# A change to a kernel

A Trainium2 kernel in raw Bass. Each change is traced through the code before it is run; then its result is given, and at the end why.

## The reference

~~~python
import numpy as np
import jax
import jax.numpy as jnp
def _softmax(x, axis=-1):
    return jax.nn.softmax(x, axis=axis)
def _gelu(x):
    return jax.nn.gelu(x, approximate=True)
def _silu(x):
    return jax.nn.silu(x)
def _sigmoid(x):
    return jax.nn.sigmoid(x)
def _layernorm(x, axis=-1, eps=1e-05):
    m = jnp.mean(x, axis=axis, keepdims=True)
    v = jnp.var(x, axis=axis, keepdims=True)
    return (x - m) / jnp.sqrt(v + eps)
def _scatter_add(tgt, idx, src, axis=0):
    return tgt.at[idx].add(src)
def _segment_sum(src, seg, n):
    return jax.ops.segment_sum(src, seg, n)
kernel_name = 'mk_rec_standalone_d1_rec_r8_078547'
def setup_inputs(seed: int=0):
    np.random.seed(seed)
    _w = jnp.asarray
    def _rec_inputs():
        import jax
        import jax.numpy as jnp
        _rk = jax.random.key(seed)
        r_inputs = -4.11716e-05 + 1 * jax.random.normal(jax.random.fold_in(_rk, 1), (2048, 64, 256), jnp.float32)
        return r_inputs
    r_inputs = _rec_inputs()
    def _L0_rec_setup():
        import jax, jax.numpy as jnp
        import numpy as np
        B, N, D = (1024, 64, 256)
        key = jax.random.key(seed)
        inputs = jax.random.normal(key, (B, N, D), dtype=jnp.float32)
        return {'inputs': inputs}
    _L0_rec_all = _L0_rec_setup()
    _L0_rec_in = {k: v for k, v in _L0_rec_all.items() if k in ()}
    del _L0_rec_all
    return {'r_inputs': r_inputs}
def reference(r_inputs):
    import jax
    import jax.numpy as jnp
    def _L0_rec_ref(inputs):
        import jax, jax.numpy as jnp
        import numpy as np
        B, N, D = (1024, 64, 256)
        Z = jnp.einsum('bnd,bmd->bnm', inputs, inputs)
        n = inputs.shape[1]
        li, lj = jnp.tril_indices(n, k=-1)
        return Z[:, li, lj]
    y = _L0_rec_ref(r_inputs)
    return y
_drawn_inputs = setup_inputs
def setup_inputs(seed=0):
    import zlib
    import numpy as np
    out = dict(_drawn_inputs(seed))
    spreads = {}
    factors = {}
    for name, (base, spread) in spreads.items():
        noise = np.random.default_rng([zlib.crc32(name.encode()), seed]).standard_normal(out[name].shape)
        drawn = base * np.exp(spread * noise) if base else spread * noise
        out[name] = jnp.asarray(drawn.astype(out[name].dtype))
    for name, factor in factors.items():
        out[name] = (out[name] * factor).astype(out[name].dtype)
    return out
~~~

## The kernel

This version passes the check below.

~~~python
from contextlib import ExitStack
import concourse.bass as bass
from concourse import mybir
F32 = mybir.dt.float32
PARTS = 128
HALF = PARTS // 2
BLOCK = 32
QUADRANTS = PARTS // BLOCK
SIDES = 2
def first_column(i):
    return i * (i - 1) // 2
def gram_lower_triangle(nc: bass.Bass, x: bass.AP, y: bass.AP):
    BATCHES, ROWS, DIM = x.shape
    PACKED = y.shape[1]
    JOINED = 8
    PAIR = 2
    PAIRS = JOINED // PAIR
    CHUNKS = DIM // BLOCK
    SLOTS = BLOCK * JOINED // ROWS // SIDES
    PER_SIDE = QUADRANTS * SLOTS
    TILE = SIDES * PER_SIDE
    TILES = BATCHES // TILE
    IN_RING = 8
    LATE = {4: 0, 5: 1}
    ARRAY_TILES = QUADRANTS * SIDES
    LAP = 3
    LAPS = -(-TILES // LAP)
    BLANK = LAPS * LAP - TILES
    SET_TILES = (2, 1)
    SETS = len(SET_TILES)
    BANKS = 4
    GROUP_TILES = 8
    GROUP = GROUP_TILES * TILE
    GROUPS = TILES // GROUP_TILES
    KEPT = GROUP // SIDES
    RUNS = KEPT // BLOCK
    KEPT_RING = 3
    PIECES = 4
    LONG_PIECES = PIECES // 2
    PIECE = ROWS // PIECES
    PIECE_LAG = GROUP_TILES + 3
    PACK_LAG = 2 * PIECE_LAG + 1
    STORES = SIDES * 16
    x_joined = x.rearrange("b (i r) d -> (b i) (r d)", r=JOINED)
    with ExitStack() as stack:
        def sbuf(name, shape):
            return stack.enter_context(nc.sbuf_tensor(name, shape, F32))
        def semaphore(name):
            return stack.enter_context(nc.semaphore(name))
        x_in = sbuf("x_in", [PARTS, IN_RING, JOINED * DIM])
        x_turned = sbuf("x_turned", [PARTS, LAP, CHUNKS, SLOTS, SIDES, ROWS])
        products = sbuf("products", [PARTS, KEPT_RING, ROWS, KEPT])
        row_halves = sbuf("row_halves", [PARTS, ROWS, RUNS, BLOCK])
        packed_rows = sbuf("packed_rows", [PARTS, 2, RUNS, PACKED])
        bank_sets = [stack.enter_context(nc.psum_tensor(f"bank_set{s}", [PARTS, BANKS, 8, ROWS], F32))
                     for s in range(SETS)]
        loaded = [semaphore(f"loaded{k}") for k in range(IN_RING)]
        turned = [semaphore(f"turned{j}") for j in range(LAP)]
        kept = [semaphore(f"set_kept{s}") for s in range(SETS)]
        tile_multiplied = [semaphore(f"tile_multiplied{j}") for j in range(LAP)]
        rows_turned = semaphore("rows_turned")
        packed_home = semaphore("packed_home")
        packed_across = semaphore("packed_across")
        last_carried = semaphore("last_carried")
        last_packed = semaphore("last_packed")
        stored = [semaphore(f"stored{b}") for b in range(2)]
        block = stack.enter_context(nc.Block())
        def place(t):
            return divmod(t + BLANK, LAP)
        def set_of(j):
            return (0, j) if j < SET_TILES[0] else (1, j - SET_TILES[0])
        def piece_rows(piece):
            return slice(ROWS - (piece + 1) * PIECE, ROWS - piece * PIECE)
        def wait_packed_free(engine, group):
            if group >= 2:
                engine.wait_ge(stored[group % 2], group // 2 * STORES)
        def pack_short(copy, group, i):
            at = first_column(i)
            return copy(packed_rows[:, group % 2, :, at:at + i], row_halves[:, i, :, 0:i])
        def pack_long_pair(copy, group, i):
            at = first_column(i)
            two = packed_rows[:, group % 2, :, at:at + 2 * i].rearrange("p h (w c) -> p h w c", w=2)
            return copy(two[:, :, :, 0:BLOCK], row_halves[:, i:i + 2].rearrange("p w h j -> p h w j"))
        def carry_across(copy, group, i, side):
            first, at = side * HALF, first_column(i)
            return copy(packed_rows[first:first + BLOCK, group % 2, :, at + BLOCK:at + i],
                        row_halves[first + BLOCK:first + HALF, i, :, 0:i - BLOCK])
        def store(engine, group, columns):
            rows = y[group * GROUP:(group + 1) * GROUP, columns].rearrange("(h q s) c -> s q h c", h=RUNS, s=SIDES)
            for side in range(SIDES):
                engine.dma_start(rows[side],
                                 packed_rows[side * HALF:side * HALF + BLOCK, group % 2, :, columns]).then_inc(
                    stored[group % 2], 16)
        @block.sync
        def _(sync):
            def load(t):
                k = t % IN_RING
                if t >= IN_RING:
                    lap, j = place(t - IN_RING)
                    sync.wait_ge(turned[j], (lap + 1) * LAP)
                elif t in LATE:
                    lap, j = place(LATE[t])
                    sync.wait_ge(tile_multiplied[j], (lap + 1) * ARRAY_TILES)
                sync.dma_start(x_in[:, k], x_joined[t * PARTS:(t + 1) * PARTS]).then_inc(loaded[k], 16)
            for t in range(TILES):
                load(t)
            group, long_rows = GROUPS - 1, first_column(BLOCK)
            sync.wait_ge(packed_home, group * PIECES + LONG_PIECES)
            sync.wait_ge(packed_across, (group + 1) * LONG_PIECES)
            sync.wait_ge(last_carried, 1)
            store(sync, group, slice(long_rows, PACKED))
            sync.wait_ge(packed_home, GROUPS * PIECES - 1)
            sync.wait_ge(last_packed, 1)
            store(sync, group, slice(0, long_rows))
            for b in range(2):
                groups = (GROUPS - b + 1) // 2
                sync.wait_ge(stored[b], (groups + (1 if group % 2 == b else 0)) * STORES)
        @block.gpsimd
        def _(pool):
            pool.sem_inc(kept[1], LAP)
            for j in range(BLANK):
                nc.gpsimd.memset(x_turned[:, j, CHUNKS // 2:CHUNKS], 0.0).then_inc(turned[j], LAP - 1)
            for group in range(GROUPS):
                last_group = group == GROUPS - 1
                wait_packed_free(pool, group)
                for piece in range(LONG_PIECES):
                    pool.wait_ge(rows_turned, group * PIECES + piece + 1)
                    rows = piece_rows(piece)
                    for i in range(max(BLOCK + 1, rows.start), rows.stop):
                        for side in range(1 if last_group else SIDES):
                            last = carry_across(nc.gpsimd.tensor_copy, group, i, side)
                    last.then_inc(packed_across, 1)
            pool.wait_ge(packed_across, GROUPS * LONG_PIECES)
            pool.wait_ge(rows_turned, GROUPS * PIECES)
            rows = piece_rows(PIECES - 1)
            for i in range(1, rows.stop):
                last = pack_short(nc.gpsimd.tensor_copy, GROUPS - 1, i)
            last.then_inc(last_packed, 1)
        @block.vector
        def _(dve):
            def turn(t):
                k, (lap, j) = t % IN_RING, place(t)
                dve.wait_ge(loaded[k], (t // IN_RING + 1) * 16)
                if lap > 0:
                    dve.wait_ge(tile_multiplied[j], lap * ARRAY_TILES)
                nc.vector.transpose(
                    x_turned[:, j].rearrange("p c b s (h u n v) -> p u v (c b s h) n", h=ROWS // BLOCK, u=PAIRS, v=PAIR),
                    x_in[:, k]).then_inc(turned[j], LAP)
            def turn_rows(n):
                group, piece = divmod(n, PIECES)
                rows = piece_rows(piece)
                if piece == 0:
                    lap, j = place((group + 1) * GROUP_TILES - 1)
                    s = set_of(j)[0]
                    dve.wait_ge(kept[s], (lap + 1 + s) * LAP)
                if group > 0:
                    dve.wait_ge(packed_home, n - PIECES + 1)
                    if piece < LONG_PIECES:
                        dve.wait_ge(packed_across, (group - 1) * LONG_PIECES + piece + 1)
                nc.vector.transpose(
                    row_halves[:, rows].rearrange("p i h (n u v) -> p (i h) u n v", u=PAIRS, v=PAIR),
                    products[:, group % KEPT_RING, rows, :].rearrange("p i (h q) -> p (i h) q", q=BLOCK)).then_inc(
                    rows_turned, 1)
            for j in range(BLANK):
                nc.vector.memset(x_turned[:, j, 0:CHUNKS // 2], 0.0).then_inc(turned[j], 1)
            turned_rows = 0
            for t in range(TILES):
                turn(t)
                if t >= PIECE_LAG and (t - PIECE_LAG) % 2 == 0:
                    turn_rows(turned_rows)
                    turned_rows += 1
            for n in range(turned_rows, GROUPS * PIECES):
                turn_rows(n)
            wait_packed_free(dve, GROUPS - 1)
            dve.wait_ge(rows_turned, (GROUPS - 1) * PIECES + LONG_PIECES)
            for i in range(BLOCK + 1, ROWS):
                last = carry_across(nc.vector.tensor_copy, GROUPS - 1, i, 1)
            last.then_inc(last_carried, 1)
        @block.tensor
        def _(pe):
            def multiply(j, step):
                pe.wait_ge(turned[j], step)
                s, in_set = set_of(j)
                for slot in range(SLOTS):
                    at = in_set * SLOTS + slot
                    for c in range(CHUNKS):
                        if in_set == SET_TILES[s] - 1 and slot == SLOTS - 1 and c == CHUNKS - 2:
                            pe.wait_ge(kept[1 - s], step)
                        for g in range(QUADRANTS):
                            for side in range(SIDES):
                                rows = x_turned[g * BLOCK:(g + 1) * BLOCK, j, c, slot, side]
                                done = nc.tensor.matmul(
                                    bank_sets[s][side * HALF:(side + 1) * HALF, g, at, :].rearrange(
                                        "r (n u v) -> r u n v", u=PAIRS, v=PAIR),
                                    rows,
                                    rows.rearrange("d (h u e) -> d u h e", h=ROWS // BLOCK, u=PAIRS),
                                    start=c == 0, stop=c == CHUNKS - 1)
                                if c == CHUNKS - 1 and slot == SLOTS - 1:
                                    done.then_inc(tile_multiplied[j], 1)
            with pe.Fori(LAP, (LAPS + 1) * LAP, LAP) as step:
                for j in range(LAP):
                    multiply(j, step)
        @block.scalar
        def _(act):
            def keep(lap, s):
                j = SET_TILES[0] * s
                act.wait_ge(tile_multiplied[j + SET_TILES[s] - 1], (lap + 1) * ARRAY_TILES)
                begin = lap * LAP + j - BLANK
                t, end = max(0, begin), begin + SET_TILES[s]
                while t < end:
                    group, in_group = divmod(t, GROUP_TILES)
                    count = min(end - t, GROUP_TILES - in_group)
                    if group >= KEPT_RING and in_group == 0:
                        act.wait_ge(rows_turned, (group - KEPT_RING + 1) * PIECES)
                    last = nc.scalar.copy(
                        products[:, group % KEPT_RING, :, in_group * PER_SIDE:(in_group + count) * PER_SIDE].rearrange(
                            "p i (m g b) -> p i m g b", g=QUADRANTS, b=SLOTS),
                        bank_sets[s][:, :, (t - begin) * SLOTS:(t - begin + count) * SLOTS, :].rearrange(
                            "p g (m b) i -> p i m g b", b=SLOTS))
                    t += count
                last.then_inc(kept[s], LAP)
            def pack(n):
                group, quarter = divmod(n, PIECES * 4)
                piece, quarter = divmod(quarter, 4)
                if piece == 0 and quarter == 0:
                    wait_packed_free(act, group)
                if quarter == 0:
                    act.wait_ge(rows_turned, group * PIECES + piece + 1)
                first = piece_rows(piece).start + quarter * (PIECE // 4)
                for i in range(max(1, first), first + PIECE // 4):
                    if i < BLOCK:
                        last = pack_short(nc.scalar.copy, group, i)
                    elif i % 2 == 0:
                        last = pack_long_pair(nc.scalar.copy, group, i)
                if quarter == 3:
                    last.then_inc(packed_home, 1)
            def store_whole(group):
                act.wait_ge(packed_home, (group + 1) * PIECES)
                act.wait_ge(packed_across, (group + 1) * LONG_PIECES)
                store(act, group, slice(0, PACKED))
            n = 0
            stores = 0
            for lap in range(LAPS):
                for s in range(SETS):
                    keep(lap, s)
                    if n >= (stores + 1) * PIECES * 4:
                        store_whole(stores)
                        stores += 1
                    while n + PACK_LAG < (lap * LAP + (SET_TILES[0] if s == 0 else LAP) - BLANK) * 2:
                        pack(n)
                        n += 1
            for n in range(n, (GROUPS * PIECES - 1) * 4):
                if n == (GROUPS - 1) * PIECES * 4:
                    store_whole(GROUPS - 2)
                pack(n)
def kernel(r_inputs):
    import numpy as np
    from concourse import bacc
    from concourse.bass_utils import run_bass_kernel_spmd
    x = np.ascontiguousarray(r_inputs)
    batches, rows, _ = x.shape
    nc = bacc.Bacc("TRN2", target_bir_lowering=False, num_devices=1)
    x_dram = nc.dram_tensor("x_dram", x.shape, F32, kind="ExternalInput").ap()
    y_dram = nc.dram_tensor("y_dram", (batches, rows * (rows - 1) // 2), F32, kind="ExternalOutput").ap()
    gram_lower_triangle(nc, x_dram, y_dram)
    result = run_bass_kernel_spmd(nc, [{"x_dram": x}], core_ids=[0])
    return result.results[0]["y_dram"]
~~~

## The check

Each version is built for the chip and then run in the instruction-level simulator with its race detector on. The run must end, and the outputs must be finite and agree with the reference within bounds. A version can fail by a data race, a semaphore race, a deadlock, NaN or inf, wrong values, a read of memory that it has not written, or a refusal by the build. The simulator fills memory that was never written with NaN and refuses most reads of bytes that still belong to an earlier tile.

## Change 1, to the kernel above

~~~diff
--- before.py
+++ after.py
@@ -21,7 +21,7 @@
     TILE = SIDES * PER_SIDE
     TILES = BATCHES // TILE
     IN_RING = 8
-    LATE = {4: 0, 5: 1}
+    LATE, LANDED = 4, 15
     ARRAY_TILES = QUADRANTS * SIDES
     LAP = 3
     LAPS = -(-TILES // LAP)
@@ -98,9 +98,11 @@
                 if t >= IN_RING:
                     lap, j = place(t - IN_RING)
                     sync.wait_ge(turned[j], (lap + 1) * LAP)
-                elif t in LATE:
-                    lap, j = place(LATE[t])
+                elif t == LATE:
+                    lap, j = place(0)
                     sync.wait_ge(tile_multiplied[j], (lap + 1) * ARRAY_TILES)
+                elif t == LATE + 1:
+                    sync.wait_ge(loaded[LATE], LANDED)
                 sync.dma_start(x_in[:, k], x_joined[t * PARTS:(t + 1) * PARTS]).then_inc(loaded[k], 16)
             for t in range(TILES):
                 load(t)
~~~

### Trace

1. Hunks.
   - Hunk 1 replaces the dict `LATE = {4: 0, 5: 1}` by `LATE, LANDED = 4, 15`. It touches constants only.
   - Hunk 2, first branch: load 4 now waits through `t == LATE` and `place(0)` on `tile_multiplied[j]`.
   - Hunk 2, second branch: load 5 drops its wait on `tile_multiplied` of tile 1 and takes `sync.wait_ge(loaded[LATE], LANDED)`, which is `loaded[4] >= 15`. The destination `x_in[:, 5]`, the source rows and the increment of 16 are unchanged.

2. Numbers. `SLOTS = 32*8//64//2 = 2`, `PER_SIDE = 8`, `TILE = 16`, `TILES = 128`, `LAPS = 43`, `BLANK = 1`. Names: the only reader of `LATE` was `load`, and the new code uses it as an integer in `t == LATE`, `LATE + 1` and `loaded[LATE]`. No `t in LATE` is left, so no type error arises.

3. Load 4. `place(0) = divmod(1, 3) = (0, 1)`, so the wait is `tile_multiplied[1] >= 8`. The old dict gave the same value for key 4, so this branch behaves identically.

4. Can load 4's wait hang? Tile 0 needs load 0 and `turn(0)`, which adds 3 to `turned[1]`. In the first trip, j=0 needs `turned[0] >= 3`: the memsets add 1 on vector and 2 on gpsimd. Then j=1 needs `turned[1] >= 3` and `kept[1] >= 3`, the latter given by `pool.sem_inc(kept[1], LAP)`. Its eight last matmuls each add 1 to `tile_multiplied[1]`. Nothing there needs load 4 or 5.

5. Load 5. Sync has already issued load 4, whose `.then_inc(loaded[k], 16)` targets `loaded[4]`. That count must end at 16, so 15 is reached and passed. The wait cannot hang.

6. Does 15 mean the data of load 4 has landed? By the Trainium skill's DMA page, only the full 16 does. Load 4 has 128 partitions on both sides, so k=16, and at 15 one engine's share may be outstanding. Who consumes tile 4? `turn(4)` has its own `dve.wait_ge(loaded[k], (t // IN_RING + 1) * 16)`, that is 16. Sync reads nothing of `x_in[:, 4]` after its partial wait, and load 5 writes `x_in[:, 5]`, a different slot. An unfinished share of load 4 therefore cannot hurt load 5.

7. Did the removed wait protect any bytes? Slot 5 is first written by load 5 and first read by `turn(5)`, which waits `loaded[5] >= 16`. Tile 1's operands and product live in `x_turned` and PSUM, neither of which sync writes. The old wait only paced the queue.

8. Later loads: load 8 waits `turned[1] >= 3` for tile 0. Load 12 reuses slot 4 and waits `turned[2] >= 6`, since `place(4) = (1, 2)`. Load 13 reuses slot 5 with `place(5) = (2, 0)`, so `turned[0] >= 9`. Load 127 reuses slot 7 after tile 119: `place(119) = (40, 0)`, so `turned[0] >= 123`. Each depends directly on the transpose that read the slot, so none leaned on tile 1's multiplication.

9. Can different increments of `loaded[4]` meet the wait for 15? The next DMA on that semaphore is load 12, issued on the same sync stream after the wait, and also after `turn(4)` saw 16. Only load 4 can satisfy it. The hazard the skill describes, two DMAs in flight sharing a semaphore, is absent. Within load 4 any fifteen of sixteen engine completions can satisfy 15; a detector that treats these as separate producers could object. One that treats the DMA's increment as a single event of 16 sees one producer. The printed lines do not settle that model, so this stays the risk.

10. Semaphore resets: none is cleared in the printed code. The final waits on `packed_home`, `packed_across`, `last_carried`, `last_packed` and `stored` are untouched. The stores touch `packed_rows` and `y`, whose orders never used `tile_multiplied` through sync.

11. Build: the added wait is an ordinary immediate wait on a semaphore already created by `loaded = [...]`. No operand, shape or space changes.

12. Weighing. No data race, hang or unwritten read follows. The riskiest new element is the partial count `loaded[4] >= 15`. It is harmless to data because `turn(4)` waits for the full 16 and load 5 uses a fresh slot; its single producing DMA keeps different DMAs from meeting it. The forecast is a pass, with a semaphore-race report over the partial count as the main alternative.

Verdict before the run: it passes the check (chance of passing: 66 in 100).

### Result

The version failed with a semaphore race.

~~~text
SemaphoreRace: SP (I-59) waits for semaphore $104 loaded4 >= 15, which can be met part-way through SP (I-57) (incremented it to 16): on hardware the wait may pass before all of it has landed.
~~~

## Trying a fix

Step 9 of the trace named this fault: I-57 is load 4, whose increment takes `loaded4` to 16, and I-59 is load 5's wait for `LANDED`, 15, a count inside that one increment. The repair must supply a count that only the whole load meets: 16, set where `LANDED` is defined.

~~~diff
--- before.py
+++ after.py
@@ -22,5 +22,5 @@
     TILES = BATCHES // TILE
     IN_RING = 8
-    LATE, LANDED = 4, 15
+    LATE, LANDED = 4, 16
     ARRAY_TILES = QUADRANTS * SIDES
     LAP = 3
~~~

With `LANDED` at 16 the wait is met only when load 4 has raised `loaded[4]` in full, so no part-way value satisfies it. Load 4 waits only for tile 0's products, which need neither load 4 nor load 5, so no hang arises. Load 12, the next increment of `loaded[4]`, is issued by sync after this wait. The remaining risk is an order that the removed wait on tile 1 had given; every slot reuse keeps its own wait on `turned`. Chance of passing: 93 in 100.

The patched version passed the check.

The run confirms that 16 clears the race report and that the check finds no second fault behind it; the patched version was not run on a chip. The patch cures the fault and keeps the change's form: load 5 still follows load 4 rather than tile 1's products. It gives up the early pass at 15, so load 5 can no longer be issued while load 4's last share is outstanding. No other printed wait on `loaded` is partial.

## Why change 1 failed

A wait on a DMA's semaphore must not be satisfiable part-way through that DMA's increment. The rule comes from the message, and the Trainium skill's DMA page tells authors to wait for multiples of 16. Before the change load 5 waited on `tile_multiplied[j]`, whose increments come one from each of a tile's eight last matmuls.

By the code, only the checker objects: an early pass only issues load 5 sooner. That is not run on a chip.

The trace in hindsight. Step 9 went wrong. It found that "any fifteen of sixteen engine completions can satisfy 15", then left the matter to the detector's model and argued that a single producing DMA removes the hazard.

It leaned on the view that the race needs two DMAs. The check lists a semaphore race among its failures, and step 6 had already said that at 15 one engine's share may be outstanding. The printed 15 against `.then_inc(loaded[k], 16)` was enough to forecast a semaphore race.

Step 12 builds its forecast of a pass on the same ground. Its clause "its single producing DMA keeps different DMAs from meeting it" is true, but one DMA alone can meet 15 part-way.

Steps 6 and 7 hold: they show that no data is hurt, which bears on the chip but does not excuse the wait from the check. The recount of steps 2, 4 and 8 stands, and the patched version's pass agrees with it.

To carry over. When a change adds or alters a wait on a DMA's semaphore, compare the threshold with the running total of its increments. Where each DMA adds 16, a value that is not a multiple of 16 can be met inside one DMA. Unless the whole of that DMA is already ordered before the wait, this is a semaphore race to the check, even where no consumer depends on that wait.
